# A change to a kernel

A Trainium2 kernel in raw Bass. Each change is traced through the code before it is run; then its result is given, and at the end why.

## The inputs

From the reference program:

~~~python
kernel_name = 'mk_adj_resnorm_d4_adj_r2_d1a7bd'
~~~

The reference program's inputs, by name, type and shape:

~~~text
x: float32 [8, 1024, 128]
adj: float32 [8, 1024, 1024]
L0_gnn_W: float32 [128, 256]
L0_gnn_b: float32 [128]
L1_gnn_U: float32 [128, 128]
L2_gnn_W_self_w: float32 [128, 128]
L2_gnn_W_self_b: float32 [128]
L2_gnn_W_nb_w: float32 [128, 128]
L2_gnn_W_nb_b: float32 [128]
L2_gnn_A1_w: float32 [256, 128]
L2_gnn_A1_b: float32 [128]
L2_gnn_A2_w: float32 [128, 1]
L2_gnn_A2_b: float32 [1]
L3_gnn_W: float32 [256, 128]
L3_gnn_b: float32 [128]
~~~

## The kernel

This version passes the check below. Parts that the changes do not touch are left out, as marked.

~~~python
from contextlib import ExitStack
import concourse.bass as bass
from concourse import mybir
F32 = mybir.dt.float32
U32 = mybir.dt.uint32
I32 = mybir.dt.int32
U16 = mybir.dt.uint16
BF16 = mybir.dt.bfloat16
ALU = mybir.AluOpType
ACT = mybir.ActivationFunctionType
AX = mybir.AxisListType
P = 128
S = 8
RING = 4
MASKS = 4
EMPTY = -3.0e38
IS_EMPTY = -2.9e38
SCORE_OFF = -1.0e30
EPS = 1e-5
class Chain:
    def __init__(self, eng, sem, base):
        self.eng, self.sem, self.base, self.n = eng, sem, base, 0
    def step(self, ins):
        self.n += 1
        ins.then_inc(self.sem, 1)
        self.eng.wait_ge(self.sem, self.base + self.n)
def gnn_stack(nc, x, adj, w0, b0, u1, ws, bs, wn, bn, a1, ab1, a2, ab2, w3, b3, out):
    B, N, D = x.shape
    T = N // P
    H = N // 512
    LOGN = N.bit_length() - 1
    t2_dram = nc.dram_tensor("t2_dram", (N, 2 * D), F32, kind="Internal").ap()
    q3_dram = nc.dram_tensor("q3_dram", (N, D), F32, kind="Internal").ap()
    rec_dram = nc.dram_tensor("rec_dram", (N, 3 * D), F32, kind="Internal").ap()
    ctx = ExitStack()
    with ctx:
        def sb(name, shape, dt=F32):
            return ctx.enter_context(nc.sbuf_tensor(name, shape, dt))
# ... lines 39 to 79 left out
        stats = sb("stats", [P, T, 6])
        mv = sb("mv", [P, T, 2])
        sd = sb("sd", [P, T])
        rstd = sb("rstd", [P, T])
        perm_next = sb("perm_next", [P, T], U32)
        perm = sb("perm", [P, T], U32)
        abs_next = sb("abs_next", [P, T], U32)
        perm_abs = sb("perm_abs", [P, T], U32)
        nnz = sb("nnz", [P, T])
        rounds_i = sb("rounds_i", [P, T], I32)
        rounds_f = sb("rounds_f", [P, T])
        cum_f = sb("cum_f", [P, T + 1])
        cum = sb("cum", [P, 2 * (T + 1)], I32)
        lonely = sb("lonely", [P, 2 * T])
        attended = sb("attended", [P, 2 * T])
        floor = sb("floor", [P, 2 * T])
        vals = sb("vals", [P, T * N])
        cols = sb("cols", [P, T * N], U16)
        top_vals = sb("top_vals", [P, S])
        top_cols = sb("top_cols", [P, S], U16)
        rec = sb("rec", [P, T * 3 * D])
        xc = sb("xc", [P, T * D])
        xe = sb("xe", [P, T * D])
        pre3 = sb("pre3", [P, T * D])
        w0_sb = pre3[:, 0:2 * D]
        idx = sb("idx", [P, RING, S], U32)
        ring = sb("ring", [P, RING, S * 2 * D])
        zs = sb("zs", [P, 2, S * D])
        score = sb("score", [P, 2, S])
# ... lines 109 to 117 left out
        psA = ctx.enter_context(nc.psum_tensor("psA", [P, N], F32))
        psB = ctx.enter_context(nc.psum_tensor("psB", [P, N], F32))
        psC = ctx.enter_context(nc.psum_tensor("psC", [P, N], F32))
        psS = ctx.enter_context(nc.psum_tensor("psS", [P, 512], F32))
        psG = ctx.enter_context(nc.psum_tensor("psG", [P, 2 * D], F32))
# ... lines 123 to 132 left out
        s = {n: ctx.enter_context(nc.semaphore(n)) for n in names}
        filled = [ctx.enter_context(nc.semaphore(f"filled{i}")) for i in range(RING)]
        settled = {e: ctx.enter_context(nc.semaphore(f"settled_{n}")) for n, e in
# ... lines 136 to 142 left out
        def tiled(ap, w=D):
            return ap.rearrange("p (t d) -> p t d", d=w)
        def tile(ap, t, w=D):
            return ap[:, t * w:(t + 1) * w]
        def tile_dyn(ap, t, w=D, at=0, n=None):
            return ap[:, bass.ds(t * w + at, n or w)]
        def over_d(ap, n):
            return ap.unsqueeze(2).to_broadcast([P, n, D])
        def over_n(ap, n):
            return ap.unsqueeze(1).to_broadcast([P, n, D])
        def table(eng, b, t):
            return eng.value_load(cum[0:1, bass.ds((b & 1) * (T + 1) + t, 1)] if not isinstance(b, int) or
                                  not isinstance(t, int) else cum[0:1, (b % 2) * (T + 1) + t:(b % 2) * (T + 1) + t + 1],
                                  min_val=0, max_val=B * N)
        def pairs(h):
            return psC[:, h * 512:(h + 1) * 512].rearrange("p (k d) -> p k d", d=D)
        def relu2(g, k0, k1):
            return ring[:, bass.ds(g & (RING - 1), 1), k0 * 2 * D:k1 * 2 * D].rearrange(
                "p o (k d) -> p (o k) d", d=2 * D)[:, :, D:2 * D]
        def relu3(g, k0, k1):
            return ring[:, bass.ds(g & (RING - 1), 1), (S + k0) * D:(S + k1) * D].rearrange(
                "p o (k d) -> p (o k) d", d=D)
        def settle(eng):
            eng.sem_inc(settled[eng], 1)
        def slots_at(eng, t, r, first):
            return nc.s_assert_within(eng.snap(t * N + (r - first) * S), 0, T * N - S,
                                      skip_runtime_bounds_check_because="a tile has at most N / S rounds")
        block = ctx.enter_context(nc.Block())
        @block.sync
        def _(sp):
            def load(n):
                sp.dma_start(tiled(xa[:, :]), x_v[n]).then_inc(s["x_in"], 16)
                sp.dma_start(tiled(edges[:, :], N), adj_v[n]).then_inc(s["adj_in"], 16)
            def store_tables(n):
                sp.wait_ge(s["t2_ready"], n + 1)
                settle(sp)
                sp.dma_start(t2_v, t2[:, :, :]).then_inc(s["t2_stored"], 16)
                for i, src in enumerate((pre2, xb, xa)):
                    sp.dma_start(rec_v[:, :, i * D:(i + 1) * D], tiled(src[:, :])).then_inc(s["rec_stored"], 16)
            load(0)
            weights = [(w0_sb[:, :], w0), (u1_sb[:, :], u1), (ws_sb[:, :], ws), (wn_sb[:, :], wn),
# ... lines 184 to 190 left out
            assert len(weights) == WEIGHTS
            for dst, src in weights:
                sp.dma_start(dst, src).then_inc(s["weights"], 16)
            store_tables(0)
            def relay(b, t0, t1, before):
                with sp.Fori(table(sp, b, t0), table(sp, b, t1)) as r:
                    g = sp.snap(r + before)
                    for slot in range(RING):
                        with sp.If((g & (RING - 1)) == slot):
                            sp.wait_ge(filled[slot], ((g >> 2) + 1) * (S * 16))
                            sp.sem_inc(s["landed"], 1)
            def graph(b, dense):
                sp.wait_ge(s["perm_ready"], b + 1)
                settle(sp)
                if dense:
                    sp.wait_ge(s["rec_stored"], 48 * (b + 1))
                    settle(sp)
                    sp.wait_ge(s["listed"], T * (b + 1))
                    settle(sp)
                    load(b + 1)
                start, finish = table(sp, b, 0), table(sp, b, T)
                relay(b, 0, T, start)
                relay(b, 0, TABLE_STEPS, finish)
                if dense:
                    store_tables(b + 1)
                relay(b, TABLE_STEPS, T, finish)
            with sp.Fori(0, B - 1) as b:
                graph(b, True)
            graph(B - 1, False)
        @block.gpsimd
        def _(pool):
            nc.gpsimd.memset(ident[:, :], 0.0).then_inc(s["const_pool"], 1)
            pool.wait_ge(s["const_pool"], 1)
            nc.gpsimd.affine_select(out=ident[:, :], in_=ident[:, :], compare_op=ALU.not_equal, fill=1.0, base=0,
                                    pattern=[[-1, P]], channel_multiplier=1).then_inc(s["const_pool"], 1)
            nc.gpsimd.iota(node[:, :, 0], [[P, T]], base=0, channel_multiplier=1,
                           allow_small_or_imprecise_dtypes=True).then_inc(s["const_pool"], 1)
            nc.gpsimd.iota(position[:, :], [[1, N]], base=0, channel_multiplier=0,
                           allow_small_or_imprecise_dtypes=True).then_inc(s["const_pool"], 1)
            def index(ap):
                return bass.IndirectOffsetOnAxis(ap=ap, axis=0)
            def gather(b, t0, t1, src, width, before, per_tile=None):
                with pool.Fori(t0, t1) as t:
                    if per_tile:
                        per_tile(t)
                    first, end = table(pool, b, t), table(pool, b, t + 1)
                    with pool.Fori(first, end) as r:
                        at = slots_at(pool, t, r, first)
                        g = pool.snap(r + before)
                        pool.wait_ge(s["ring_free"], g + 1)
                        settle(pool)
                        for slot in range(RING):
                            with pool.If((g & (RING - 1)) == slot):
                                nc.gpsimd.tensor_copy(idx[:, slot, :], cols[:, bass.ds(at, S)]
                                                      ).then_inc(s["idx_ready"], 1)
                                pool.wait_ge(s["idx_ready"], g + 1)
                                settle(pool)
                                for k in range(S):
                                    nc.gpsimd.indirect_dma_start(
                                        out=ring[:, slot, k * width:(k + 1) * width], out_offset=None, in_=src,
                                        in_offset=index(idx[:, slot, k:k + 1])).then_inc(filled[slot], 16)
            def sorted_rows(n):
                pool.wait_ge(s["x2_ready"], n + 1)
                pool.wait_ge(s["perm_ready"], n + 1)
                settle(pool)
                for t in range(T):
                    nc.gpsimd.indirect_dma_start(out=tile(edges, t, N), out_offset=None, in_=adj_rows,
                                                 in_offset=index(abs_next[:, t:t + 1])).then_inc(s["rows_in"], 16)
            def write_out(b):
                pool.wait_ge(s["out_ready"], b + 1)
                settle(pool)
                for t in range(T):
                    nc.gpsimd.indirect_dma_start(out=out_rows, out_offset=index(perm_abs[:, t:t + 1]),
                                                 in_=tile(xe, t), in_offset=None).then_inc(s["out_stored"], 16)
            def graph(b, dense):
                pool.wait_ge(s["t2_stored"], 16 * (b + 1))
                pool.wait_ge(s["rec_stored"], 48 * (b + 1))
                settle(pool)
                for t in range(T):
                    nc.gpsimd.indirect_dma_start(out=tile(rec, t, 3 * D), out_offset=None, in_=rec_dram,
                                                 in_offset=index(perm_next[:, t:t + 1])).then_inc(s["rec_in"], 16)
                start, finish = table(pool, b, 0), table(pool, b, T)
                def wait_listed(t):
                    pool.wait_ge(s["listed"], T * b + t + 1)
                    settle(pool)
                gather(b, 0, 1, t2_dram, 2 * D, start, wait_listed)
                with pool.If(b > 0) if not isinstance(b, int) else ExitStack():
                    write_out(b - 1)
                gather(b, 1, T, t2_dram, 2 * D, start, wait_listed)
                if dense:
                    sorted_rows(b + 1)
                pool.wait_ge(s["q3_ready"], b + 1)
                settle(pool)
                for t in range(T):
                    nc.gpsimd.indirect_dma_start(out=q3_dram, out_offset=index(perm[:, t:t + 1]), in_=q3[:, t, :],
                                                 in_offset=None).then_inc(s["q3_stored"], 16)
                pool.wait_ge(s["q3_stored"], 16 * T * (b + 1))
                settle(pool)
                gather(b, 0, T, q3_dram, D, finish)
            sorted_rows(0)
            with pool.Fori(0, B - 1) as b:
                graph(b, True)
            graph(B - 1, False)
# ... lines 294 to 296 left out
        def _(act):
            def copy(dst, src):
                return nc.scalar.activation(dst, src, ACT.Copy)
            def deviation(ready, done, n):
                act.wait_ge(s[ready], n + 1)
                nc.scalar.activation(sd[:, :], mv[:, :, 1], ACT.Sqrt, bias=eps[:, :]).then_inc(s[done], 1)
            def dense(n, step):
                if step == 1:
                    act.wait_ge(s["x0T_ps"], n + 1)
                    copy(xT[:, :], psA[:, :]).then_inc(s["x0T"], 1)
                    act.wait_ge(s["adj_in"], 16 * (n + 1))
                    c = Chain(act, s["act_steps"], n * 2 * T)
                    for t in range(T):
                        c.step(nc.scalar.activation(aT[:, :], tile(edges, t, N), ACT.Copy,
                                                    accum_out=rdeg[:, t:t + 1]))
                    act.sem_inc(s["rowsum"], 1)
                elif step == 2:
                    act.wait_ge(s["sn_ps"], n + 1)
                    copy(aT[:, :], psB[:, :]).then_inc(s["snT"], 1)
                elif step == 4:
                    deviation("mvd_ready", "sdd_ready", 2 * n)
                elif step == 6:
                    act.wait_ge(s["key_ps"], n + 1)
                    c = Chain(act, s["act_steps"], n * 2 * T + T)
                    for t in range(T):
                        c.step(nc.scalar.activation(nT[:, :], psB[:, :], ACT.Sign, bias=minus_key[:, t:t + 1],
                                                    accum_out=rank[:, t:t + 1]))
                    act.sem_inc(s["ranked"], 1)
                elif step == 9:
                    act.wait_ge(s["hot_used"], n + 1)
                    copy(nT[0:2, :], psA[0:2, :]).then_inc(s["orderT"], 1)
                elif step == 13:
                    act.wait_ge(s["agg_ps"], n + 1)
                    copy(aT[:, :], psB[:, :]).then_inc(s["aggT"], 1)
                elif step == 14:
                    deviation("mvd_ready", "sdd_ready", 2 * n + 1)
            def tables(n, step):
                if step == 0:
                    act.wait_ge(s["x2T_ps"], n + 1)
                    copy(xT[:, :], psA[:, :]).then_inc(s["x2T"], 1)
                elif step == 1:
                    act.wait_ge(s["hT_ps"], n + 1)
                    nc.scalar.activation(aT[:, :], psB[:, :], ACT.Identity, bias=bs_col[:, :])
                    nc.scalar.activation(nT[:, :], psA[:, :], ACT.Identity, bias=bn_col[:, :]).then_inc(s["hT"], 1)
            def attend_round(b, start, r):
                g = act.snap(r + start)
                new = bass.ds(r & 1, 1)
                old = bass.ds(1 - (r & 1), 1)
                act.wait_ge(s["shift_ready"], r + 1)
                act.wait_ge(s["folded"], r + 1)
# ... lines 347 to 351 left out
                for k in range(S):
                    last = nc.scalar.activation(
                        zs[:, new, k * D:(k + 1) * D].rearrange("p o d -> p (o d)"),
                        ring[:, bass.ds(g & (RING - 1), 1), k * 2 * D:k * 2 * D + D].rearrange("p o d -> p (o d)"),
                        ACT.Copy, scale=e[:, new, k:k + 1].rearrange("p o k -> p (o k)"))
                    if k % (S // 2) == S // 2 - 1:
                        last.then_inc(s["scaled"], 1)
                act.wait_ge(s["scaled"], 2 * r + 4)
                act.sem_inc(s["ring_free"], 1)
            def attend(b, t0, t1):
                start = table(act, b, 0)
                with act.Fori(table(act, b, t0), table(act, b, t1)) as r:
                    attend_round(b, start, r)
            def attend_tile(b, t, between):
                start, first, end = table(act, b, 0), table(act, b, t), table(act, b, t + 1)
                attend_round(b, start, first)
                between()
                with act.Fori(first + 1, end) as r:
                    attend_round(b, start, r)
            def pool_pairs(b, t0, t1):
                finish = table(act, b, T)
                with act.Fori(t0, t1) as t:
# ... lines 374 to 391 left out
                        act.sem_inc(s["ring_free"], 1)
            def graph(b, dense_too):
                act.wait_ge(s["perm_ready"], b + 1)
                settle(act)
                if dense_too:
                    for t in range(T):
                        attend_tile(b, t, lambda: dense(b + 1, 2 * t))
                        if 2 * t + 1 < DENSE_STEPS:
                            dense(b + 1, 2 * t + 1)
                            settle(act)
                else:
                    attend(b, 0, T)
                deviation("mvp_ready", "sdp_ready", 2 * b)
                act.wait_ge(s["x3T_ps"], b + 1)
                copy(xT[:, :], psA[:, :]).then_inc(s["x3T"], 1)
                act.wait_ge(s["x3T"], b + 1)
                if dense_too:
                    for t in range(TABLE_STEPS):
                        settle(act)
                        pool_pairs(b, t, t + 1)
                        tables(b + 1, t)
                    settle(act)
                    pool_pairs(b, TABLE_STEPS, T)
                else:
                    settle(act)
                    pool_pairs(b, 0, T)
                deviation("mvp_ready", "sdp_ready", 2 * b + 1)
                act.wait_ge(s["sdp_ready"], 2 * b + 2)
                settle(act)
# ... lines 421 to 432 left out
        def _(dve):
# ... lines 434 to 439 left out
            dve.wait_ge(s["const_mem"], 1)
            dve.wait_ge(s["const_pool"], 4)
            dve.wait_ge(s["weights"], 16 * WEIGHTS)
            v.tensor_sub(w3_sb[:, 0, :], w3_sb[:, 0, :], w3_sb[:, 1, :]).then_inc(s["const_mem"], 1)
            dve.sem_inc(s["ring_free"], RING)
# ... lines 445 to 448 left out
            dve.sem_inc(s["pooled"], 1)
            def norm(c, ready, done, n, src, dst):
                for t in range(T):
                    last = v.bn_stats(stats[:, t, :], tile(src, t))
                c.step(last)
                settle(dve)
                for t in range(T):
                    last = v.bn_aggr(mv[:, t, :], stats[:, t, :])
                last.then_inc(s[ready], 1)
                dve.wait_ge(s[ready], n + 1)
                dve.wait_ge(s[done], n + 1)
                c.step(v.reciprocal(rstd[:, :], sd[:, :]))
                for t in range(T):
                    last = v.tensor_scalar(tile(dst, t), tile(src, t), mv[:, t, 0:1], rstd[:, t:t + 1],
                                           ALU.subtract, ALU.mult)
                return last
            def dense(n, step):
                if step not in CHAINED:
                    return
                before = sum(k for at, k in CHAINED.items() if at < step)
                c = Chain(dve, s["dve_steps"], n * sum(CHAINED.values()) + before)
                def count_edges(t0, t1):
                    for t in range(t0, t1):
                        last = v.tensor_scalar(mask[:, t % MASKS, :], tile(edges, t, N), 0.0, 0.0, ALU.not_equal,
                                               ALU.add, accum_out=node[:, t, 1:2])
                    c.step(last)
                def layer1_masks(k0, k1):
                    for k in range(k0, k1):
                        if k >= MASKS:
                            dve.wait_ge(s["mask_used"], T * n + k - MASKS + 1)
                        v.tensor_scalar(mask[:, k % MASKS, :], tile(edges, k, N), 0.0, None, ALU.is_gt
                                        ).then_inc(s["mask_ready"], 1)
                def one_hot(t0, t1):
                    for t in range(t0, t1):
                        v.tensor_scalar(hot[:, t, :], position[:, :], rank[:, t:t + 1], None, ALU.is_equal
                                        ).then_inc(s["hot_ready"], 1)
                if step == 0:
                    dve.wait_ge(s["adj_in"], 16 * (n + 1))
                    count_edges(0, T // 2)
                elif step == 1:
                    count_edges(T // 2, T)
                    v.tensor_copy(node_hi[:, :, :], node[:, :, :])
                    c.step(v.scalar_tensor_tensor(key[:, :], node[:, :, 1], float(N), node[:, :, 0],
                                                  ALU.mult, ALU.subtract))
                    v.tensor_tensor(node_lo[:, :, :], node[:, :, :], node_hi[:, :, :], ALU.subtract)
                    v.tensor_scalar(minus_key[:, :], key[:, :], -1.0, None, ALU.mult)
                    v.tensor_tensor(tiled(nT[:, :]), over_n(ident[:, :], T), over_d(key[:, :], T), ALU.mult
                                    ).then_inc(s["diag_ready"], 1)
                elif step == 4:
                    dve.wait_ge(s["rowsum"], n + 1)
                    c.step(v.reciprocal(rdeg[:, :], rdeg[:, :]))
                    dve.wait_ge(s["l0_ps"], n + 1)
                    v.tensor_tensor(tiled(xb[:, :]), tiled(psB[:, :]), over_d(rdeg[:, :], T), ALU.mult
                                    ).then_inc(s["l0_read"], 1)
                    dve.wait_ge(s["l0_read"], n + 1)
                    c.step(v.tensor_tensor(xb[:, :], xb[:, :], psA[:, :], ALU.add))
                    c.step(v.tensor_tensor(tiled(xb[:, :]), tiled(xb[:, :]), over_n(b0_row[:, :], T), ALU.add))
                    c.step(v.scalar_tensor_tensor(xb[:, :], xb[:, :], 0.0, xa[:, :], ALU.max, ALU.add))
                    norm(c, "mvd_ready", "sdd_ready", 2 * n, xb, xa).then_inc(s["x1_ready"], 1)
                elif step == 7:
                    dve.wait_ge(s["ranked"], n + 1)
                    c.step(v.tensor_scalar(rank[:, :], rank[:, :], N - 1.0, 0.5, ALU.add, ALU.mult))
                    one_hot(0, T)
                elif step == 9:
                    dve.wait_ge(s["hot_used"], n + 1)
                    layer1_masks(0, MASKS)
                elif step == 11:
                    layer1_masks(MASKS, T)
                    dve.wait_ge(s["order2_ps"], n + 1)
                    v.tensor_copy(perm_next[:, :], ps_node[:, :, 0])
                    v.tensor_scalar(abs_next[:, :], ps_node[:, :, 0], base[:, :], None, ALU.add)
                    c.step(v.tensor_copy(nnz[:, :], ps_node[:, :, 1]))
                    c.step(v.tensor_scalar(base[:, :], base[:, :], float(N), None, ALU.add))
                    odd = n & 1 if not isinstance(n, int) else n % 2
                    flags = bass.ds(odd * T, T)
                    v.tensor_scalar(lonely[:, flags], nnz[:, :], 0.0, None, ALU.is_equal)
                    v.tensor_scalar(attended[:, flags], nnz[:, :], 0.0, None, ALU.is_gt)
                    v.tensor_scalar(floor[:, flags], nnz[:, :], float(N), EMPTY, ALU.is_ge, ALU.mult)
                    c.step(v.tensor_scalar(rounds_i[:, :], nnz[:, :], S + 1.0, S - 1.0, ALU.max, ALU.add))
                    c.step(v.tensor_scalar(rounds_i[:, :], rounds_i[:, :], 3, None, ALU.logical_shift_right))
                    c.step(v.tensor_copy(rounds_f[:, :], rounds_i[:, :]))
                    c.step(v.tensor_copy(cum_f[:, 0:1], cum_f[:, T:T + 1]))
                    c.step(v.tensor_tensor_scan(cum_f[:, 1:T + 1], rounds_f[:, :], zeros[:, :], cum_f[:, 0:1],
                                                ALU.add, ALU.add))
                    v.tensor_copy(cum[:, bass.ds(odd * (T + 1), T + 1)], cum_f[:, :]).then_inc(s["perm_ready"], 1)
                    dve.wait_ge(s["perm_ready"], n + 1)
                elif step == 14:
                    dve.wait_ge(s["col_ps"], n + 1)
                    c.step(v.reciprocal(rcol[:, :], ps_col))
                    dve.wait_ge(s["l1_ps"], n + 1)
                    dve.wait_ge(s["x1_ready"], n + 1)
                    c.step(v.tensor_tensor(tiled(xb[:, :]), tiled(psA[:, :]), over_d(rcol[:, :], T), ALU.mult))
                    c.step(v.scalar_tensor_tensor(xb[:, :], xb[:, :], 0.0, xa[:, :], ALU.max, ALU.add))
                    norm(c, "mvd_ready", "sdd_ready", 2 * n + 1, xb, xa).then_inc(s["x2_ready"], 1)
                settle(dve)
                assert c.n == CHAINED[step], (step, c.n)
            def tables(n, step):
                if step == 2:
                    dve.wait_ge(s["hself_ps"], n + 1)
                    v.tensor_tensor(tiled(xb[:, :]), tiled(psB[:, :]), over_n(bs_row[:, :], T), ALU.add)
                    v.tensor_tensor(t2[:, :, 0:D], tiled(psA[:, :]), over_n(bn_row[:, :], T), ALU.add
                                    ).then_inc(s["hnb_ready"], 1)
                elif step == 3:
                    dve.wait_ge(s["q_ps"], n + 1)
                    v.tensor_tensor(tiled(pre2[:, :]), tiled(psB[:, :]), over_n(ab1_row[:, :], T), ALU.add)
                    v.tensor_copy(t2[:, :, D:2 * D], tiled(psA[:, :])).then_inc(s["t2_ready"], 1)
                    dve.wait_ge(s["mean_ps"], n + 1)
                    v.tensor_scalar(hmean[:, :], ps_mean, 1.0 / N, None, ALU.mult)
                settle(dve)
            def list_edges(n, t):
# ... lines 559 to 562 left out
                settle(dve)
                first, end = table(dve, n, t), table(dve, n, t + 1)
                def take(r, lc, peeled=False):
                    at = slots_at(dve, t, r, first)
                    settle(dve)
                    lc.step(v.max(top_vals[:, :], row))
                    settle(dve)
                    lc.step(v.max_index(top_cols[:, :], top_vals[:, :], row))
                    copied = v.scalar_tensor_tensor(vals[:, bass.ds(at, S)], top_vals[:, :], IS_EMPTY,
                                                    top_vals[:, :], ALU.is_gt, ALU.mult)
                    if peeled:
                        copied.then_inc(s["dve_list"], 1)
                    v.tensor_copy(cols[:, bass.ds(at, S)], top_cols[:, :]).then_inc(s["dve_list"], 1)
                take(first, Chain(dve, s["dve_list"], first * 4), True)
                with dve.Fori(first + 1, end) as r:
                    lc = Chain(dve, s["dve_list"], r * 4)
                    lc.step(v.match_replace(row, top_vals[:, :], row, EMPTY))
                    take(r, lc)
                dve.wait_ge(s["dve_list"], end * 4)
                dve.sem_inc(s["listed"], 1)
            def fold(t, r):
                par = bass.ds(r & 1, 1)
                dve.wait_ge(s["exp_done"], r + 1)
                v.scalar_tensor_tensor(total[:, bass.ds(t, 1)], total[:, bass.ds(t, 1)], rescale[:, par],
                                       esum[:, par], ALU.mult, ALU.add)
                dve.wait_ge(s["sum_ready"], r + 3)
                v.scalar_tensor_tensor(tile_dyn(xc, t), tile_dyn(xc, t), rescale[:, par],
                                       psG[:, bass.ds((r & 1) * D, D)], ALU.mult, ALU.add
                                       ).then_inc(s["folded"], 1)
            def scores(b, t, r, first, start, last_tile):
                rc = Chain(dve, s["dve_attend"], r * 3)
                at = slots_at(dve, t, r, first)
# ... lines 595 to 616 left out
                v.tensor_scalar(negm[:, new], mx[:, :], -1.0, negm[:, old], ALU.mult, ALU.min
                                ).then_inc(s["shift_ready"], 1)
            def attend_tile(b, t, last_tile, between=None):
                start, first, end = table(dve, b, 0), table(dve, b, t), table(dve, b, t + 1)
                scores(b, t, first, first, start, last_tile)
                if between:
                    between()
                with dve.Fori(first + 1, end) as r:
                    scores(b, t, r, first, start, t)
            def pool_pairs(b, t0, t1, dense):
                with dve.Fori(t0, t1) as t:
                    first, end = table(dve, b, t), table(dve, b, t + 1)
# ... lines 629 to 639 left out
            def graph(b, dense_too):
# ... lines 641 to 647 left out
                def order():
                    with dve.If(b > 0) if not isinstance(b, int) else ExitStack():
                        dve.wait_ge(s["out_stored"], 16 * T * b)
                        settle(dve)
                    v.tensor_copy(perm[:, :], perm_next[:, :])
                    v.tensor_copy(perm_abs[:, :], abs_next[:, :])
                    c.step(v.tensor_tensor(tiled(xe[:, :]), over_n(hmean[:, :], T), over_d(lonely[:, flags], T),
                                           ALU.mult))
                    c.step(v.tensor_tensor(tiled(xe[:, :]), tiled(xe[:, :]), rec_v3[:, :, D:2 * D], ALU.add))
                    settle(dve)
# ... lines 658 to 670 left out
                fold(T - 1, end - 1)
                dve.wait_ge(s["folded"], end + 2)
                c.step(v.reciprocal(rtot[:, :], total[:, :]))
                c.step(v.tensor_tensor(rtot[:, :], rtot[:, :], attended[:, flags], ALU.mult))
# ... lines 675 to 714 left out
        def _(pe):
            def mm(dst, lhsT, rhs, start=True, stop=True):
                return nc.tensor.matmul(dst, lhsT, rhs, start=start, stop=stop)
            def transpose_states(src):
                for t in range(T):
                    last = nc.tensor.transpose(tile(psA, t), tile(src, t), ident[:, :])
                return last
            def rows(dst, srcT, w):
                for t in range(T):
                    last = mm(tile(dst, t), srcT[:, t * P:(t + 1) * P], w)
                return last
            def dense(n, step):
                def sums(h):
                    for k in range(T):
                        last = mm(psB[:, h * 512:(h + 1) * 512], tile(xa, k),
                                  edges[:, k * N + h * 512:k * N + (h + 1) * 512], k == 0, k == T - 1)
                    return last
                def aggregate(k0, k1):
                    for k in range(k0, k1):
                        pe.wait_ge(s["mask_ready"], T * n + k + 1)
                        for h in range(H):
                            last = mm(psB[:, h * 512:(h + 1) * 512], tile(xa, k),
                                      mask[:, k % MASKS, h * 512:(h + 1) * 512], k == 0, k == T - 1)
                        last.then_inc(s["mask_used"], 1)
                if step == 0:
                    pe.wait_ge(s["x_in"], 16 * (n + 1))
                    transpose_states(xa).then_inc(s["x0T_ps"], 1)
                    pe.wait_ge(s["adj_in"], 16 * (n + 1))
                    sums(0)
                elif step == 1:
                    sums(1).then_inc(s["sn_ps"], 1)
                elif step == 3:
                    pe.wait_ge(s["x0T"], n + 1)
                    rows(psA, xT, w0T[:, 0, :])
                    pe.wait_ge(s["snT"], n + 1)
                    rows(psB, aT, w0T[:, 1, :]).then_inc(s["l0_ps"], 1)
                elif step == 4:
                    for t in range(T):
                        for k in range(T):
                            last = mm(psS[:, t:t + 1], edges[:, k * N + t * P:k * N + (t + 1) * P], ones[:, 0:1],
                                      k == 0, k == T - 1)
                    last.then_inc(s["col_ps"], 1)
                elif step == 5:
                    pe.wait_ge(s["diag_ready"], n + 1)
                    pe.wait_ge(s["l0_read"], n + 1)
                    for h in range(H):
                        last = mm(psB[:, h * 512:(h + 1) * 512], ones[:, :], nT[:, h * 512:(h + 1) * 512])
                    last.then_inc(s["key_ps"], 1)
                elif step == 8:
                    pe.wait_ge(s["x1_ready"], n + 1)
                    pe.wait_ge(s["hot_ready"], T * (n + 1))
                    for h in range(H):
                        for t in range(T):
                            for i, part_of in enumerate((node_hi, node_lo)):
                                last = mm(psA[0:2, h * 512:(h + 1) * 512], part_of[:, t, :],
                                          hot[:, t, h * 512:(h + 1) * 512], t == 0 and i == 0,
                                          t == T - 1 and i == 1)
                    last.then_inc(s["hot_used"], 1)
                elif step == 10:
                    pe.wait_ge(s["orderT"], n + 1)
                    settle(pe)
                    for t in range(T):
                        last = nc.tensor.transpose(ps_node[:, t, :], nT[0:2, t * P:(t + 1) * P], ident[0:2, 0:2])
                    last.then_inc(s["order2_ps"], 1)
                    aggregate(0, MASKS)
                elif step == 12:
                    aggregate(MASKS, T)
                    pe.wait_ge(s["mask_used"], T * (n + 1))
                    pe.sem_inc(s["agg_ps"], 1)
                elif step == 14:
                    pe.wait_ge(s["aggT"], n + 1)
                    rows(psA, aT, u1_sb[:, :]).then_inc(s["l1_ps"], 1)
                settle(pe)
            def tables(n, step):
                if step == 0:
                    pe.wait_ge(s["x2_ready"], n + 1)
                    transpose_states(xa).then_inc(s["x2T_ps"], 1)
                elif step == 1:
                    pe.wait_ge(s["x2T"], n + 1)
                    for dst, w in ((psB, ws_sb), (psA, wn_sb)):
                        for h in range(H):
                            last = mm(dst[:, h * 512:(h + 1) * 512], w[:, :], xT[:, h * 512:(h + 1) * 512])
                    last.then_inc(s["hT_ps"], 1)
                elif step == 2:
                    pe.wait_ge(s["hT"], n + 1)
                    rows(psB, xT, ws_sb[:, :])
                    rows(psA, xT, wn_sb[:, :]).then_inc(s["hself_ps"], 1)
                elif step == 3:
                    pe.wait_ge(s["hnb_ready"], n + 1)
                    for t in range(T):
                        last = mm(ps_mean, ones[:, :], t2[:, t, 0:D], t == 0, t == T - 1)
                    last.then_inc(s["mean_ps"], 1)
                    rows(psB, aT, a1_sb[:, 0, :])
                    rows(psA, nT, a1_sb[:, 1, :]).then_inc(s["q_ps"], 1)
                settle(pe)
            def fill(g, rows_of, own):
                slot = bass.ds(g & (RING - 1), 1)
                pe.wait_ge(s["landed"], g + 1)
                for h in range(2):
                    pe.wait_ge(s["z_free"], 2 * g + h + 1)
                    mm(pairs(h), ident[:, :], rows_of(slot, h), True, False)
                    mm(pairs(h), ident[:, :], over_n(own, S // 2), False, True).then_inc(s["z_ready"], 1)
            def fill2(t, g):
                fill(g, lambda slot, h: ring[:, slot, h * S * D:(h + 1) * S * D].rearrange(
                    "p o (k d) -> p (o k) d", d=2 * D)[:, :, D:2 * D], tile_dyn(rec, t, 3 * D, 0, D))
            def fill3(t, g):
                fill(g, lambda slot, h: ring[:, slot, h * S * D // 2:(h + 1) * S * D // 2].rearrange(
                    "p o (k d) -> p (o k) d", d=D), tile_dyn(pre3, t))
            def weighted_sum(r):
                for k in range(S):
                    if k % (S // 2) == 0:
                        pe.wait_ge(s["scaled"], 2 * r + 3 + k // (S // 2))
                    last = mm(psG[:, bass.ds((r & 1) * D, D)], ident[:, :],
                              zs[:, bass.ds(r & 1, 1), k * D:(k + 1) * D].rearrange("p o d -> p (o d)"),
                              k == 0, k == S - 1)
                last.then_inc(s["sum_ready"], 1)
            def attend_tile(b, t, first_of_all, between=None):
                start, first, end = table(pe, b, 0), table(pe, b, t), table(pe, b, t + 1)
                fill2(t, first + start)
                if not first_of_all:
                    weighted_sum(first - 1)
                if between:
                    between()
                with pe.Fori(first + 1, end) as r:
                    fill2(t, r + start)
                    weighted_sum(r - 1)
            def pool_pairs(b, t0, t1):
                finish = table(pe, b, T)
                with pe.Fori(t0, t1) as t:
                    with pe.Fori(table(pe, b, t), table(pe, b, t + 1)) as r:
                        fill3(t, r + finish)
            def graph(b, dense_too):
                pe.wait_ge(s["perm_ready"], b + 1)
                pe.wait_ge(s["rec_in"], 16 * T * (b + 1))
                settle(pe)
                if dense_too:
                    for t in range(T):
                        attend_tile(b, t, t == 0, lambda: dense(b + 1, 2 * t))
                        if 2 * t + 1 < DENSE_STEPS:
                            dense(b + 1, 2 * t + 1)
                else:
                    attend_tile(b, 0, True)
                    with pe.Fori(1, T) as t:
                        attend_tile(b, t, False)
                weighted_sum(table(pe, b, T) - 1)
                pe.wait_ge(s["x3_ready"], b + 1)
                transpose_states(xe).then_inc(s["x3T_ps"], 1)
                pe.wait_ge(s["x3T"], b + 1)
                rows(psB, xT, w3_sb[:, 0, :])
                rows(psA, xT, w3_sb[:, 1, :]).then_inc(s["l3_ps"], 1)
                pe.wait_ge(s["pre3_ready"], b + 1)
                settle(pe)
                if dense_too:
                    for t in range(TABLE_STEPS):
                        pool_pairs(b, t, t + 1)
                        tables(b + 1, t)
                    pool_pairs(b, TABLE_STEPS, T)
                else:
                    pool_pairs(b, 0, T)
            pe.wait_ge(s["weights"], 16 * WEIGHTS)
            pe.wait_ge(s["const_pool"], 4)
            pe.wait_ge(s["const_mem"], 2)
            for h in range(2):
                last = nc.tensor.transpose(psA[:, h * D:(h + 1) * D], w0_sb[:, h * D:(h + 1) * D], ident[:, :])
            last.then_inc(s["w0T_ps"], 1)
            pe.wait_ge(s["w0T"], 1)
            for step in range(DENSE_STEPS):
                dense(0, step)
            for step in range(TABLE_STEPS):
                tables(0, step)
            with pe.Fori(0, B - 1) as b:
                graph(b, True)
            graph(B - 1, False)
WEIGHTS = 15
DENSE_STEPS = 15
TABLE_STEPS = 4
CHAINED = {0: 1, 1: 2, 4: 6, 7: 1, 9: 0, 11: 7, 14: 5}
PAIR_STEPS = 14
_INS = ['x', 'adj', 'L0_gnn_W', 'L0_gnn_b', 'L1_gnn_U', 'L2_gnn_W_self_w', 'L2_gnn_W_self_b', 'L2_gnn_W_nb_w',
        'L2_gnn_W_nb_b', 'L2_gnn_A1_w', 'L2_gnn_A1_b', 'L2_gnn_A2_w', 'L2_gnn_A2_b', 'L3_gnn_W', 'L3_gnn_b']
def kernel(**inputs):
    import numpy as _np
    import concourse.bacc as _bacc
    from concourse import mybir as _mybir
    from concourse.bass_utils import run_bass_kernel_spmd as _run
    nc = _bacc.Bacc("TRN2", target_bir_lowering=False, num_devices=1)
    arrays, args = {}, []
    for name in _INS:
        a = _np.ascontiguousarray(inputs[name])
        arrays[f"in_{name}_dram"] = a
        args.append(nc.dram_tensor(f"in_{name}_dram", a.shape, _mybir.dt.from_np(a.dtype), kind="ExternalInput").ap())
    shape = inputs['x'].shape
    args.append(nc.dram_tensor("out_0_dram", shape, _mybir.dt.float32, kind="ExternalOutput").ap())
# ... lines 908 to 911 left out
~~~

## The check

Each version is built for the chip and then run in the instruction-level simulator with its race detector on. The run must end, and the outputs must be finite and agree with the reference within bounds. A version can fail by a data race, a semaphore race, a deadlock, NaN or inf, wrong values, a read of memory that it has not written, or a refusal by the build. The simulator fills memory that was never written with NaN and refuses most reads of bytes that still belong to an earlier tile. The race detector takes semaphore waits and drains, with what follows from them, as order. Queue order serves between TensorE's matmuls and transposes, except in the row-tile case below; on another engine it does not order a compute instruction's write after an earlier compute instruction's read, whatever the distance. It also counts as data races, when nothing orders them, two engines on one PSUM bank and 32-partition quadrant, reads included; two matmuls from different row tiles of one tiling mode into one bank and quadrant; and two Pool instructions in which different Q7 cores both read or both write the same 16 partitions, the cores being counted from each operand's start partition. A wait on an engine's compute instruction covers its earlier compute instructions. Most reads of SBUF or PSUM bytes last written under another tensor's name are refused, padding included.

## Change 1, to the kernel above

~~~diff
--- before.py
+++ after.py
@@ -89,6 +89,7 @@
         rounds_i = sb("rounds_i", [P, T], I32)
         rounds_f = sb("rounds_f", [P, T])
         cum_f = sb("cum_f", [P, T + 1])
+        fullest = sb("fullest", [P, 2 * T], I32)
         cum = sb("cum", [P, 2 * (T + 1)], I32)
         lonely = sb("lonely", [P, 2 * T])
         attended = sb("attended", [P, 2 * T])
@@ -210,10 +211,10 @@
                     load(b + 1)
                 start, finish = table(sp, b, 0), table(sp, b, T)
                 relay(b, 0, T, start)
-                relay(b, 0, TABLE_STEPS, finish)
+                relay(b, 0, TABLE_STEPS + 2, finish)
                 if dense:
                     store_tables(b + 1)
-                relay(b, TABLE_STEPS, T, finish)
+                relay(b, TABLE_STEPS + 2, T, finish)
             with sp.Fori(0, B - 1) as b:
                 graph(b, True)
             graph(B - 1, False)
@@ -227,28 +228,45 @@
                            allow_small_or_imprecise_dtypes=True).then_inc(s["const_pool"], 1)
             nc.gpsimd.iota(position[:, :], [[1, N]], base=0, channel_multiplier=0,
                            allow_small_or_imprecise_dtypes=True).then_inc(s["const_pool"], 1)
+            for slot in range(RING):
+                nc.gpsimd.memset(ring[:, slot, :], 0.0).then_inc(s["const_pool"], 1)
+            pool.wait_ge(s["const_pool"], 4 + RING)
             def index(ap):
                 return bass.IndirectOffsetOnAxis(ap=ap, axis=0)
             def gather(b, t0, t1, src, width, before, per_tile=None):
+                def fetch(r, at, left):
+                    g = pool.snap(r + before)
+                    pool.wait_ge(s["ring_free"], g + 1)
+                    settle(pool)
+                    for slot in range(RING):
+                        with pool.If((g & (RING - 1)) == slot):
+                            nc.gpsimd.tensor_copy(idx[:, slot, :], cols[:, bass.ds(at, S)]
+                                                  ).then_inc(s["idx_ready"], 1)
+                            pool.wait_ge(s["idx_ready"], g + 1)
+                            settle(pool)
+                            def slots(k0, k1):
+                                for k in range(k0, k1):
+                                    nc.gpsimd.indirect_dma_start(
+                                        out=ring[:, slot, k * width:(k + 1) * width], out_offset=None, in_=src,
+                                        in_offset=index(idx[:, slot, k:k + 1])).then_inc(filled[slot], 16)
+                            if left is None:
+                                slots(0, S)
+                            else:
+                                for k in range(0, S, 2):
+                                    with pool.If(left > k):
+                                        slots(k, k + 2)
+                                    with pool.Else():
+                                        pool.inc_swdge_sem([filled[slot]], [32])
                 with pool.Fori(t0, t1) as t:
                     if per_tile:
                         per_tile(t)
                     first, end = table(pool, b, t), table(pool, b, t + 1)
-                    with pool.Fori(first, end) as r:
-                        at = slots_at(pool, t, r, first)
-                        g = pool.snap(r + before)
-                        pool.wait_ge(s["ring_free"], g + 1)
-                        settle(pool)
-                        for slot in range(RING):
-                            with pool.If((g & (RING - 1)) == slot):
-                                nc.gpsimd.tensor_copy(idx[:, slot, :], cols[:, bass.ds(at, S)]
-                                                      ).then_inc(s["idx_ready"], 1)
-                                pool.wait_ge(s["idx_ready"], g + 1)
-                                settle(pool)
-                                for k in range(S):
-                                    nc.gpsimd.indirect_dma_start(
-                                        out=ring[:, slot, k * width:(k + 1) * width], out_offset=None, in_=src,
-                                        in_offset=index(idx[:, slot, k:k + 1])).then_inc(filled[slot], 16)
+                    with pool.Fori(first, end - 1) as r:
+                        fetch(r, slots_at(pool, t, r, first), None)
+                    left = pool.value_load(fullest[0:1, bass.ds((b & 1) * T + t, 1)] if not isinstance(b, int) else
+                                           fullest[0:1, bass.ds((b % 2) * T + t, 1)], min_val=0, max_val=N)
+                    left = pool.snap(left + first * S + S - end * S)
+                    fetch(end - 1, slots_at(pool, t, end - 1, first), left)
             def sorted_rows(n):
                 pool.wait_ge(s["x2_ready"], n + 1)
                 pool.wait_ge(s["perm_ready"], n + 1)
@@ -313,22 +331,22 @@
                 elif step == 2:
                     act.wait_ge(s["sn_ps"], n + 1)
                     copy(aT[:, :], psB[:, :]).then_inc(s["snT"], 1)
-                elif step == 4:
+                elif step == 3:
                     deviation("mvd_ready", "sdd_ready", 2 * n)
-                elif step == 6:
+                elif step == 5:
                     act.wait_ge(s["key_ps"], n + 1)
                     c = Chain(act, s["act_steps"], n * 2 * T + T)
                     for t in range(T):
                         c.step(nc.scalar.activation(nT[:, :], psB[:, :], ACT.Sign, bias=minus_key[:, t:t + 1],
                                                     accum_out=rank[:, t:t + 1]))
                     act.sem_inc(s["ranked"], 1)
-                elif step == 9:
+                elif step == 8:
                     act.wait_ge(s["hot_used"], n + 1)
                     copy(nT[0:2, :], psA[0:2, :]).then_inc(s["orderT"], 1)
-                elif step == 13:
+                elif step == 12:
                     act.wait_ge(s["agg_ps"], n + 1)
                     copy(aT[:, :], psB[:, :]).then_inc(s["aggT"], 1)
-                elif step == 14:
+                elif step == 13:
                     deviation("mvd_ready", "sdd_ready", 2 * n + 1)
             def tables(n, step):
                 if step == 0:
@@ -494,7 +512,7 @@
                     v.tensor_scalar(minus_key[:, :], key[:, :], -1.0, None, ALU.mult)
                     v.tensor_tensor(tiled(nT[:, :]), over_n(ident[:, :], T), over_d(key[:, :], T), ALU.mult
                                     ).then_inc(s["diag_ready"], 1)
-                elif step == 4:
+                elif step == 3:
                     dve.wait_ge(s["rowsum"], n + 1)
                     c.step(v.reciprocal(rdeg[:, :], rdeg[:, :]))
                     dve.wait_ge(s["l0_ps"], n + 1)
@@ -505,14 +523,14 @@
                     c.step(v.tensor_tensor(tiled(xb[:, :]), tiled(xb[:, :]), over_n(b0_row[:, :], T), ALU.add))
                     c.step(v.scalar_tensor_tensor(xb[:, :], xb[:, :], 0.0, xa[:, :], ALU.max, ALU.add))
                     norm(c, "mvd_ready", "sdd_ready", 2 * n, xb, xa).then_inc(s["x1_ready"], 1)
-                elif step == 7:
+                elif step == 6:
                     dve.wait_ge(s["ranked"], n + 1)
                     c.step(v.tensor_scalar(rank[:, :], rank[:, :], N - 1.0, 0.5, ALU.add, ALU.mult))
                     one_hot(0, T)
-                elif step == 9:
+                elif step == 8:
                     dve.wait_ge(s["hot_used"], n + 1)
                     layer1_masks(0, MASKS)
-                elif step == 11:
+                elif step == 10:
                     layer1_masks(MASKS, T)
                     dve.wait_ge(s["order2_ps"], n + 1)
                     v.tensor_copy(perm_next[:, :], ps_node[:, :, 0])
@@ -530,10 +548,11 @@
                     c.step(v.tensor_copy(cum_f[:, 0:1], cum_f[:, T:T + 1]))
                     c.step(v.tensor_tensor_scan(cum_f[:, 1:T + 1], rounds_f[:, :], zeros[:, :], cum_f[:, 0:1],
                                                 ALU.add, ALU.add))
+                    v.tensor_copy(fullest[:, flags], nnz[:, :])
                     v.tensor_copy(cum[:, bass.ds(odd * (T + 1), T + 1)], cum_f[:, :]).then_inc(s["perm_ready"], 1)
                     dve.wait_ge(s["perm_ready"], n + 1)
-                elif step == 14:
-                    dve.wait_ge(s["col_ps"], n + 1)
+                elif step == 13:
+                    dve.wait_ge(s["col_ps"], T // 2 * (n + 1))
                     c.step(v.reciprocal(rcol[:, :], ps_col))
                     dve.wait_ge(s["l1_ps"], n + 1)
                     dve.wait_ge(s["x1_ready"], n + 1)
@@ -748,19 +767,20 @@
                     rows(psA, xT, w0T[:, 0, :])
                     pe.wait_ge(s["snT"], n + 1)
                     rows(psB, aT, w0T[:, 1, :]).then_inc(s["l0_ps"], 1)
-                elif step == 4:
-                    for t in range(T):
+                elif step in (2, 5, 6, 8):
+                    t0 = (2, 5, 6, 8).index(step) * 2
+                    for t in range(t0, t0 + 2):
                         for k in range(T):
                             last = mm(psS[:, t:t + 1], edges[:, k * N + t * P:k * N + (t + 1) * P], ones[:, 0:1],
                                       k == 0, k == T - 1)
                     last.then_inc(s["col_ps"], 1)
-                elif step == 5:
+                elif step == 4:
                     pe.wait_ge(s["diag_ready"], n + 1)
                     pe.wait_ge(s["l0_read"], n + 1)
                     for h in range(H):
                         last = mm(psB[:, h * 512:(h + 1) * 512], ones[:, :], nT[:, h * 512:(h + 1) * 512])
                     last.then_inc(s["key_ps"], 1)
-                elif step == 8:
+                elif step == 7:
                     pe.wait_ge(s["x1_ready"], n + 1)
                     pe.wait_ge(s["hot_ready"], T * (n + 1))
                     for h in range(H):
@@ -770,18 +790,18 @@
                                           hot[:, t, h * 512:(h + 1) * 512], t == 0 and i == 0,
                                           t == T - 1 and i == 1)
                     last.then_inc(s["hot_used"], 1)
-                elif step == 10:
+                elif step == 9:
                     pe.wait_ge(s["orderT"], n + 1)
                     settle(pe)
                     for t in range(T):
                         last = nc.tensor.transpose(ps_node[:, t, :], nT[0:2, t * P:(t + 1) * P], ident[0:2, 0:2])
                     last.then_inc(s["order2_ps"], 1)
                     aggregate(0, MASKS)
-                elif step == 12:
+                elif step == 11:
                     aggregate(MASKS, T)
                     pe.wait_ge(s["mask_used"], T * (n + 1))
                     pe.sem_inc(s["agg_ps"], 1)
-                elif step == 14:
+                elif step == 13:
                     pe.wait_ge(s["aggT"], n + 1)
                     rows(psA, aT, u1_sb[:, :]).then_inc(s["l1_ps"], 1)
                 settle(pe)
@@ -886,9 +906,9 @@
                 graph(b, True)
             graph(B - 1, False)
 WEIGHTS = 15
-DENSE_STEPS = 15
+DENSE_STEPS = 14
 TABLE_STEPS = 4
-CHAINED = {0: 1, 1: 2, 4: 6, 7: 1, 9: 0, 11: 7, 14: 5}
+CHAINED = {0: 1, 1: 2, 3: 6, 6: 1, 8: 0, 10: 7, 13: 5}
 PAIR_STEPS = 14
 _INS = ['x', 'adj', 'L0_gnn_W', 'L0_gnn_b', 'L1_gnn_U', 'L2_gnn_W_self_w', 'L2_gnn_W_self_b', 'L2_gnn_W_nb_w',
         'L2_gnn_W_nb_b', 'L2_gnn_A1_w', 'L2_gnn_A1_b', 'L2_gnn_A2_w', 'L2_gnn_A2_b', 'L3_gnn_W', 'L3_gnn_b']
~~~

### Trace

1. The hunks, in order.
 - `fullest`: new SBUF tensor, [P, 2*T] I32, 64 bytes a partition.
 - SP: `store_tables(b + 1)` now follows six relayed layer-3 tiles instead of four.
 - Pool start: four memsets of `ring`, each incrementing `const_pool`, then a wait for 8.
 - Pool `gather`: the round body becomes `fetch`; the last round of a tile skips slot pairs by `left`, with `inc_swdge_sem` in `Else`.
 - ACT: dense steps 4, 6, 9, 13, 14 become 3, 5, 8, 12, 13.
 - DVE: 4, 7, 9, 11, 14 become 3, 6, 8, 10, 13; `fullest` is written; `col_ps` is awaited at `T // 2 * (n + 1)`.
 - PE: column sums split over steps 2, 5, 6, 8; the others become 4, 7, 9, 11, 13.
 - Constants: `DENSE_STEPS` 14, new `CHAINED`.

2. Sizes. `pairs(h)` takes 512 columns of psC for two halves, and S/2*D = 512 gives D = 128. The Trainium skill's PSUM page gives eight banks of 512 fp32. psS and psG take one each, so psA, psB and psC at N = 1024 take the other six. Hence T = 8, H = 2, and `TABLE_STEPS + 2` = 6 < T.

3. Can the later store block? SP relays tiles 0 to 5 and then waits for `t2_ready`. PE runs tables(b+1, 3) after pool tile 3, so that needs only four tiles relayed. The remaining relay needs nothing from the store. `t2_stored` and `rec_stored` are next needed by graph b+1. The next overwrite of xa is by `load`, after `rec_stored` reaches 48*(b+1), and DVE step 3 writes xb after `adj_in` of that load. No cycle.

4. `const_pool`. Increments 1 to 4 come from the old instructions, 5 to 8 from the memsets, all on Pool. DVE and PE wait for 4. Could a memset stand in for an iota? A wait on an engine's compute instruction covers its earlier compute instructions, so the fourth increment is the second iota's. The memsets start at partition 0 as the others do, so each core keeps its own 16 partitions. Pool waits for 8 before any ring DMA.

5. Value of `left`. ACT sums sign(key_j - key_i), and `(sum + N-1) * 0.5` is the number of greater keys, so positions descend by degree. `ps_node[:, t, :]` puts position t*128+p at partition p, so partition 0 holds the tile's largest degree. Rounds are (max(nnz, 9) + 7) >> 3. For nnz 9: 2 rounds, left = 9 + 8 - 16 = 1, and pair 0 is fetched. For 20: 3 rounds, left = 4, pairs 0 and 2. For 1024: 128 rounds, left 8, all four.
 For nnz 5: 2 rounds, left = -3. Is a negative register harmful? Signed, every pair is skipped, and round 2 holds no edge for any row; unsigned, all are fetched as before. Either is right. Odd left 3: 3 > 2 fetches slots 2 and 3. No real edge is skipped.

6. Loop and counts. With at least two rounds, `Fori(first, end - 1)` runs at least once and `fetch(end - 1, ...)` completes the same g sequence. `slots_at` at the last round is t*N + (rounds-1)*8, at most t*N + 1016. `idx_ready` rises once per g. For `filled[slot]`, left = 3 gives 4 DMAs * 16 = 64 plus two increments of 32 = 128, equal to the `S * 16` in the relay's wait. Can the early 32s satisfy the wait without a DMA? The threshold is the full cumulative sum, and the next use of the slot starts only after `ring_free` >= g+1: 4 initial plus g-3 releases, hence round g-4. No substitute increment exists. The Trainium skill does not say what `inc_swdge_sem` is; its effect is taken as its arguments state.

7. Skipped slots are still read. First trip: ring holds the memset zeros, ordered through Pool's wait, `filled`, SP's wait and `landed`. Later trips: old t2 or q3 rows from landed DMAs, or the results that `relu2` and `relu3` place over them in the ring, finite. The written `vals` are (top > IS_EMPTY)*top, so 0 for an empty entry. The use of that mask in `scores` and `pool_pairs` is partly left out. Before the change such slots also held an arbitrary row, so a mask must already neutralise them; finite stale data times zero keeps that.

8. `fullest` ordering. DVE copies nnz into parity n & 1 just before the `cum` copy that increments `perm_ready`; nnz was stepped. F32 to I32 on SBUF is the conversion `cum` makes. Pool's graph b follows `sorted_rows(b)`, which waits for `perm_ready` >= b+1, covering the earlier copy. The overwrite comes with n = b+2, in graph b+1. Pool's last read precedes the final `fetch` of graph b, whose settle, idx copy and DMAs lead through `landed` to PE and DVE before graph b+1. Index and max_val N fit.

9. Dense sequence, even steps after a tile's first round, odd after the tile. PE 3 waits for ACT 1 and 2. DVE 3 waits for PE 3, ACT 3 for DVE 3's `mvd_ready`, and DVE then for `sdd_ready`. Is the same-step meeting safe? PE reaches step 3 needing `z_free` and `scaled` from rounds that DVE and ACT finish before their own step 3. PE 4 needs DVE 1 and DVE 3; ACT 5 needs PE 4; DVE 6 needs ACT 5; PE 7 needs DVE 6; ACT 8 and DVE 8 need PE 7; PE 9 needs both; DVE 10 needs PE 9; PE 11 needs DVE 10; ACT 12 needs PE 11; PE 13 needs ACT 12; DVE 13 needs PE 13 and ACT 13. Every edge goes forward or stays in the step without a cycle. First tile-3 round: weighted_sum of tile 2's last round needs ACT's work before step 5. DVE's call sites in `graph` are partly left out.

10. Ends. `2 * t + 1` = 13 < 14 at t = 6; at t = 7 step 14 matches no branch on PE or ACT, and `step not in CHAINED` returns on DVE. Chain bases: 0, 1, 3, 9, 10, 10, 17, total 22 as before, in the same order, and seven steps in step 10 still hold.

11. Column sums. psS groups for t = 0,1 / 2,3 / 4,5 / 6,7 each close with k == T-1; a later start clears bits, not data. `col_ps` gains 4 per n = T//2. Does a DVE read of the bank overlap? `ps_node` is read after `order2_ps` of PE 9, later than PE 8; `ps_col` after col_ps and l1_ps; `ps_mean` of graph b is read before DVE's attention, which gates PE by `z_free`. PE now reads `edges` until step 8; the overwriting `sorted_rows` waits for `x2_ready`, raised by DVE 13 after `col_ps`.

12. psB: PE 4 waits for `l0_read`; PE 9 follows `mask_ready`, after DVE 6 and `ranked`. psA: PE 7 waits for `x1_ready`, after DVE read psA. nT: ACT 5 follows `key_ps`. `perm_next` is overwritten in step 10, half a tile earlier; where `order()` reads it is left out, so this stays a residual risk.

13. No printed fault. The riskiest new access is the read of skipped ring slots, closed by the memsets with `pool.wait_ge(s["const_pool"], 4 + RING)` and by the 32s in `Else` that keep 128 per slot. The forecast is a pass, with doubt for the unseen call sites and the builder call.

Verdict before the run: it passes the check (chance of passing: 75 in 100).

### Result

The version passed the check.

## Why change 1 passed

A near version failed with a data race:

~~~text
PsumBankConflict: PSUM bank conflict (core 0): DVE READ(psS) and the earlier PE WRITE(psS) both use PSUM bank 6, partitions 0-31, and nothing orders them: the earlier instruction is PE instruction #150 and engine DVE is only synchronized with PE instructions through #140.
Prior Instruction I-13799 :  PE Matmult out=[dt.float32@psS_set+7:[[512, 128], [1, 1]]] in=[dt.float32@ones_set:[[128, 128], [1, 1]], dt.float32@edges_set+1920:[[8192, 128], [1, 128]]] start_tensor_calc=False stop_tensor_calc=False tile_size=(128, 128) tile_position=(0, 0) 
[cut]
~~~

From that version to this one:

~~~diff
--- before.py
+++ after.py
@@ -257,5 +257,5 @@
                                         slots(k, k + 2)
                                     with pool.Else():
-                                        pool.sem_inc(filled[slot], 32)
+                                        pool.inc_swdge_sem([filled[slot]], [32])
                 with pool.Fori(t0, t1) as t:
                     if per_tile:
@@ -768,6 +768,6 @@
                     pe.wait_ge(s["snT"], n + 1)
                     rows(psB, aT, w0T[:, 1, :]).then_inc(s["l0_ps"], 1)
-                elif step in (5, 6, 8, 10):
-                    t0 = (5, 6, 8, 10).index(step) * 2
+                elif step in (2, 5, 6, 8):
+                    t0 = (2, 5, 6, 8).index(step) * 2
                     for t in range(t0, t0 + 2):
                         for k in range(T):
~~~

The easiest place to break was the shared bank psS. PE writes the column sums there, and DVE step 10 reads `ps_node[:, :, 0]` after `dve.wait_ge(s["order2_ps"], n + 1)`. The near run reports a DVE read of psS, so `ps_node` very likely lies there, though its definition is left out.

In the near version the sums stood at `(5, 6, 8, 10)`. The last pair then followed the transposes that raise `order2_ps`, and DVE's wait did not cover it. The message names such a matmul. `psS_set+7` is t = 7, and `edges_set+1920` is 1*1024 + 896, so k = 1, in PE step 10. DVE was synchronized only through #140, while the write was #150.

Here `elif step in (2, 5, 6, 8):` puts t = 6, 7 in step 8, before the step 9 transposes. TensorE matmuls complete in program order, as the Trainium skill's PSUM page says, and a wait on an engine's compute instruction covers its earlier compute instructions. So `order2_ps` covers every column sum. Different columns would not help: that page makes one bank and quadrant the unit of collision, reads included.

The other differing line, `inc_swdge_sem` for `sem_inc`, is not tied to this message. What `sem_inc` alone would have done is not shown.

On a chip. No chip run of this version is shown, and a pass in the simulator leaves that open.

The trace in hindsight. The forecast was right. Step 11 decided it: "`ps_node` is read after `order2_ps` of PE 9, later than PE 8" is the order that the near version lacked. Step 13 nevertheless named the skipped ring slots as the riskiest access.

Step 12 has one false figure, "half a tile earlier". By the printed ACT and PE schedule, step 11 ran after tile 5 and step 10 runs after tile 5's first round, so the move spans all of tile 5's rounds but one. Step 11 also misplaces one read: `c.step(v.reciprocal(rcol[:, :], ps_col))` stands before the wait for `l1_ps`, so `ps_col` is read after `col_ps` alone; DVE's earlier wait for `order2_ps` in step 10 already covers the transposes of PE 9, so the conclusion holds. In step 3 the count `48*(b+1)` is one graph short: after `store_tables(b + 1)` the next `load` runs in graph b+1, where the awaited count is 48*(b+2).

Step 6 took the meaning of `inc_swdge_sem` from its arguments. Step 7 inferred the mask from left-out lines of `scores` and `pool_pairs`. Step 9 rested on unseen DVE call sites, and step 12 on the unseen call of `order()`. The pass settles these doubts for the simulator.

To carry over. When matmuls move to another step, check every PSUM bank they write for another engine's read. In one bank and quadrant they must be covered by a semaphore that the reading engine awaits before that read, or follow a TensorE wait from which the read's completion follows, even when the columns differ.
